# A change to a kernel

A Trainium2 kernel in raw Bass. Each change is traced through the code before it is run; then its result is given, and at the end why.

## The inputs

The reference program's inputs, by name, type and shape:

~~~text
x: float32 [16, 64, 512]
ctx_4096: float32 [16, 64, 512]
pos_BxS2: int32 [16, 64]
mask_BxSxS2_ik0: int32 [16, 64, 64]
L0_xattn_Wq: float32 [64, 64]
L0_xattn_bq: float32 [64]
L0_xattn_Wk: float32 [64, 64]
L0_xattn_bk: float32 [64]
L0_xattn_Wv: float32 [64, 64]
L0_xattn_bv: float32 [64]
L0_xattn_Wo: float32 [64, 64]
L0_xattn_bo: float32 [64]
L0_ffn_Wg: float32 [1376, 512]
L0_ffn_Wu: float32 [1376, 512]
L0_ffn_Wd: float32 [512, 1376]
L0_ffn_ag: float32 [1376]
L0_ffn_au: float32 [1376]
L0_ffn_ad: float32 [512]
L1_xattn_Wq: float32 [512, 4096]
L1_xattn_Wk: float32 [512, 1024]
L1_xattn_Wv: float32 [512, 1024]
L1_xattn_Wo: float32 [4096, 512]
L1_ffn_gate_w: float32 [512, 8]
L1_ffn_expert_w: float32 [8, 512, 512]
~~~

## The kernel

This version passes the check below. Parts that the changes do not touch are left out, as marked.

~~~python
from contextlib import ExitStack
import concourse.bass as bass
import numpy as np
from concourse import mybir
F32 = mybir.dt.float32
F32R = mybir.dt.float32r
I32 = mybir.dt.int32
U32 = mybir.dt.uint32
ALU = mybir.AluOpType
ACT = mybir.ActivationFunctionType
AX_X = mybir.AxisListType.X
P = 128
BATCH, SEQ, E = 16, 64, 512
TT = BATCH * SEQ // P
EC = E // P
EPS = 1e-5
WH, WD, WIN = 8, 8, 16
BLK = 16
KEYS = 2 * BLK
# ... lines 20 to 22 left out
INTER = 1376
IT = -(-INTER // P)
# ... lines 25 to 28 left out
EXPERTS = 8
C_ID, C_HM, C_HH, C_BAND, C_IOTA, C_END = np.cumsum([0, P, WH, WH // 2, KEYS, EXPERTS]).tolist()
# ... lines 31 to 45 left out
def live(n, total):
    return not isinstance(n, int) or 0 <= n < total
# ... lines 48 to 62 left out
def allocator(nc, stack):
    def sb(name, shape, dt=F32):
        return stack.enter_context(nc.sbuf_tensor(name, shape, dt))
    def sem(name):
        return stack.enter_context(nc.semaphore(name))
    return sb, sem
def norm_stats(nc, vec, src, tiles, stats, mv, veps, sem_stats, sem_aggr, sem_veps, loaded=None):
    for t in tiles:
        if loaded:
            vec.wait_ge(loaded[t], 16)
        nc.vector.bn_stats(stats[:, t, :], src[:, t, :]).then_inc(sem_stats, 1)
    for t in tiles:
        vec.wait_ge(sem_stats, t + 1)
        nc.vector.bn_aggr(mv[:, t, :], stats[:, t, :]).then_inc(sem_aggr, 1)
# ... lines 77 to 139 stand in the diff
    FIRST = 2
    with ExitStack() as st:
        sb, sem = allocator(nc, st)
        ident = sh.const[:, C_ID:C_HM]
        hm = sh.const[:, C_HM:C_HH]
        hh4 = sh.const[:, C_HH:C_BAND]
# ... lines 146 to 152 stand in the diff
        qp = sb("wa_qp", [P, E])
        qx = sb("wa_qx", [P, 2, E // BLK, WH, BLK])
        kp = sb("wa_kp", [P, 2, PAD + E + PAD])
        vp = sb("wa_vp", [P, 2, PAD + E + PAD])
        sm = sb("wa_sm", [P, 4, 2 * 2 * 4, KEYS])
        mx, su, rc = (sb("wa_" + x, [P, 4, 16]) for x in ("mx", "su", "rc"))
# ... lines 159 to 161 left out
        SC = sh.PS[:, 0:2, 0:256]
        OH = sh.PS[:, 2:6, 0:2 * HH * BLK]
        CT = [sh.PS[:, 2, :], sh.PS[:, 3, :]]
# ... lines 165 to 172 stand in the diff
        S = {x: sem("wa_" + x) for x in names}
# ... lines 174 to 189 stand in the diff
                    ctx = sh.CTX[:, bass.ds(t, 1), :].rearrange("p a e -> p (a e)")
                    nc.tensor.matmul(PJ, wT[:, which, :], ctx, start=True, stop=True).then_inc(done, 1)
                def step(n, u, t):
                    q = u % 4
                    if live(t + 1, TT):
# ... lines 195 to 200 stand in the diff
                        if q == 1:
                            pe.wait_ge(S["q_biased"], t + 2)
                            project_context(t + 1, 1, S["k_mm"])
# ... lines 204 to 209 stand in the diff
                        if c >= 2:
                            pe.wait_ge(S["ct_lo"], c - 1)
                        for k in range(EC):
# ... lines 213 to 220 left out
                    if live(m, UNITS):
                        slot, qm = w // 4, w % 4
# ... lines 223 to 231 left out
                    if live(n, UNITS):
                        for g in range(2):
                            for i in range(4):
                                for b2 in range(2):
                                    rows = slice(b2 * SEQ, (b2 + 1) * SEQ)
# ... lines 237 to 259 left out
                    if live(m, UNITS):
                        for g in range(2):
                            for quarter in range(4):
                                for i in range(4):
                                    rows = slice(i * KEYS, (i + 1) * KEYS)
                                    chan = slice(quarter * 32, (quarter + 1) * 32)
                                    b2, half = quarter // 2, quarter % 2
# ... lines 267 to 273 left out
            def _(vec):
                def statistics(k, tiles):
                    norm_stats(nc, vec, sh.X, tiles, stats, mv, veps, S["stats"], S["aggr"], S["veps"], x_loaded)
                    some = slice(tiles[0], tiles[-1] + 1)
                    vec.wait_ge(S["std"], k)
                    nc.vector.reciprocal(rstd[:, some], std[:, some]).then_inc(S["rstd"], 1)
# ... lines 280 to 288 stand in the diff
                    one = bass.ds(t, 1)
                    nc.vector.tensor_scalar(xn[:, slot:slot + 1, :], sh.X[:, one, :], mv[:, one, 0], rstd[:, one],
                                            ALU.subtract, ALU.mult).then_inc(S["normed"], 1)
                def add_bias(t, which, mm, dst, ready):
                    vec.wait_ge(S[mm], t + 1)
# ... lines 294 to 299 stand in the diff
                    if isinstance(n, int) and n == 0:
                        statistics(2, range(FIRST, TT))
                    if isinstance(n, int) and c < TT:
                        vec.wait_ge(S["ct_hi"], c + 1)
                        tok = slice(c * P, (c + 1) * P)
# ... lines 305 to 310 stand in the diff
                    if live(t + 1, TT):
                        if q == 0:
                            if not isinstance(t, int) or t >= 0:
# ... lines 314 to 317 left out
                        if q == 2:
                            if not isinstance(t, int) or t >= 1:
                                vec.wait_ge(S["vt_mm"], 4 * t)
# ... lines 321 to 332 stand in the diff
                        if not isinstance(n, int) or m >= 2:
                            vec.wait_ge(S["oh_mm"], m - 1)
                        nc.vector.transpose(pt[:, w % 2, :, :, :].rearrange("p b g x -> p (b g x)"),
# ... lines 336 to 350 left out
                    if live(m, UNITS):
# ... lines 352 to 355 left out
                        for h in range(HH):
                            part = OH[:, :, h * 2 * BLK:(h + 1) * 2 * BLK]
                            if h == 0:
                                nc.vector.tensor_scalar(own, part, hh4[:, h:h + 1], None, ALU.mult).then_inc(S["selected"], 1)
                            else:
                                vec.wait_ge(S["selected"], (HH - 1) * m + h)
                                nc.vector.scalar_tensor_tensor(own, part, hh4[:, h:h + 1], own, ALU.mult,
                                                               ALU.add).then_inc(S["selected" if h < HH - 1 else "oh_copied"], 1)
# ... lines 364 to 373 stand in the diff
                    if live(m, UNITS):
                        gp.wait_ge(S["maxed"], m + 1)
# ... lines 376 to 384 left out
                    if live(n, UNITS):
                        gp.wait_ge(S["keyed"], n + 1)
                        s = sm[:, u % 4, :, :]
                        nc.gpsimd.tensor_tensor(s, s, band.unsqueeze(1).broadcast_to([P, 16, KEYS]),
                                                ALU.add).then_inc(S["banded"], 1)
# ... lines 390 to 403 stand in the diff
                    nc.scalar.activation(std[:, some], veps[:, some], ACT.Sqrt).then_inc(S["std"], 1)
                deviations(1, range(FIRST))
                act.wait_ge(S["const_loaded"], 16)
                def step(n, u, t):
                    q, slot = u % 4, u // 4
# ... lines 409 to 416 left out
                    if live(m, UNITS):
# ... lines 418 to 420 left out
                        nc.scalar.activation(vt[:, (u - 3) % 2, :, :].rearrange("p g x -> p (g x)"), VT,
                                             ACT.Copy).then_inc(S["vt_copied"], 1)
                    m, w = n - 1, (u - 1) % 4
# ... lines 424 to 429 stand in the diff
                            if not isinstance(t, int) or t >= 1:
                                act.wait_ge(S["sc_mm"], 4 * t)
                        for h in range(3 * q - 3, min(3 * q, WH)):
                            last = nc.scalar.activation(qx[:, 1 - slot, :, h, :], qp[:].rearrange("p (k t) -> p k t", t=BLK),
                                                        ACT.Copy, scale=hm[:, h:h + 1])
# ... lines 435 to 492 stand in the diff
                    for c in range(EC):
                        if raw is draw:
# ... lines 495 to 499 left out
                def inner(out, wT, slot, half, w):
                    tok = slice(half * HALF, (half + 1) * HALF)
# ... lines 502 to 506 left out
                def down(i, slot, tiles, w):
                    for t in tiles:
                        if not isinstance(i, int) or 8 * i + t >= 4:
                            pe.wait_ge(S["added"], 8 * i + (t - 3))
                        tok = slice(t * P, (t + 1) * P)
                        mm3(nc, D[:, t % 4, :], hh[:w, slot, tok], hl[:w, slot, tok],
                            dT[0][:w, slot, :], dT[1][:w, slot, :], True, True).then_inc(S["d_mm"], 1)
                def step(s, u, j):
# ... lines 515 to 526 stand in the diff
                            pe.wait_ge(S["silu"], 2 * i)
                        inner(G, gT, 1 - u, 0, width(i)).then_inc(S["g_mm"], 1)
                    if live(o, IT):
                        pe.wait_ge(S["h_split"], 2 * o + 2)
# ... lines 531 to 541 left out
                    if live(o, IT):
                        down(o, u, (2, 3), width(o))
                    if live(i, IT):
# ... lines 545 to 550 stand in the diff
                    if live(i, IT):
                        pe.wait_ge(S["gated"], 2 * i + 1)
                        inner(U, uT, 1 - u, 1, width(i)).then_inc(S["u_mm"], 1)
                    if live(o, IT):
                        down(o, u, (6, 7), width(o))
# ... lines 556 to 567 stand in the diff
                        act.wait_ge(S["gated"], 2 * i + half - 1)
                    act.wait_ge(S["columns"], i + 1)
                    nc.scalar.activation(sg[:w, half, :], G[:w, :], ACT.Silu, scale=column).then_inc(S["silu"], 1)
                def h_high(i, slot, half, w):
                    act.wait_ge(S["gated"], 2 * i + half + 1)
                    if not isinstance(i, int) or i >= 2:
# ... lines 574 to 582 stand in the diff
                    if live(i, IT):
                        a = col[:width(i), 1 - u, 0:1]
                        silu(i, 0, width(i), a)
                    if live(s, IT):
                        high(T[1], uT, u, width(s), (S["u_tr"], s + 1), "u_hi",
# ... lines 588 to 606 stand in the diff
                    vec.wait_ge(S["silu"], 2 * i + half + 1)
                    if not isinstance(i, int) or i >= 1:
                        vec.wait_ge(S["h_split"], 2 * i + half - 1)
                    nc.vector.scalar_tensor_tensor(hf[:w, half, :], U[:w, :], column, sg[:w, half, :],
                                                   ALU.mult, ALU.mult).then_inc(S["gated"], 1)
# ... lines 612 to 621 stand in the diff
                        add_down(o, (0, 1))
                    if live(s, IT):
                        low(T[1], uT, u, width(s), (S["u_hi"], s + 1), "u_split")
                    if live(i, IT):
                        a = col[:width(i), 1 - u, 1:2]
                        gate(i, 0, width(i), a)
# ... lines 628 to 634 stand in the diff
                        gate(i, 1, width(i), a)
# ... lines 636 to 652 stand in the diff
                    nc.gpsimd.tensor_tensor(hl[:w, slot, tok], hf[:w, half, :], hh[:w, slot, tok].bitcast(F32),
                                            ALU.subtract).then_inc(S["h_split"], 1)
                def step(s, u, j):
# ... lines 656 to 666 stand in the diff
    AHEAD = 8
    STEPS = (-AHEAD, 8, UNITS - AHEAD, UNITS + 4, 16, TT)
    QC = GRP * HD
    KVC = 2 * HD
    with ExitStack() as st:
        sb, sem = allocator(nc, st)
        ident = sh.const[:, C_ID:C_HM]
# ... lines 674 to 698 left out
        S = {x: sem("ca_" + x) for x in names}
# ... lines 700 to 703 left out
        with nc.Block() as block:
            @block.sync
            def _(sp):
# ... lines 707 to 740 left out
            def _(pe):
                def step(n, u, g):
                    past = not isinstance(n, int)
# ... lines 744 to 755 left out
                    if live(n, UNITS):
# ... lines 757 to 762 left out
                        tok = slice(t * P, (t + 1) * P)
# ... lines 764 to 886 left out
                        nc.vector.tensor_tensor(x, x, O, ALU.add).then_inc(S["added"], 1)
# ... lines 888 to 945 left out
def routed_ffn(nc, sh, d):
# ... lines 947 to 949 left out
    with ExitStack() as st:
        sb, sem = allocator(nc, st)
# ... lines 952 to 954 left out
        graw = sb("rf_graw", [P, EC, EXPERTS])
# ... lines 956 to 965 left out
        D = sh.PS[:, 4:8, :]
        names = ("loaded0 loaded1 g_loaded g_hi g_split lg_mm lg_copied top_done at_done w_hi w_split d_mm added "
                 "chain exped stored").split()
        S = {x: sem("rf_" + x) for x in names}
        with nc.Block() as block:
            @block.sync
            def _(sp):
                def load(e, slot):
                    src = d["experts"][bass.ds(e, 1), :, :].rearrange("a (c p) o -> p (a c) o", p=P)
                    sp.dma_start(raw[:, slot, :, :], src).then_inc(S[f"loaded{slot}"], 16)
                sp.dma_start(graw[:], d["gate_w"].rearrange("(c p) e -> p c e", p=P)).then_inc(S["g_loaded"], 16)
                load(0, 0)
                load(1, 1)
                with sp.Fori(1, EXPERTS // 2) as j:
                    for u in range(2):
                        sp.wait_ge(S["w_split"], 8 * j + (4 * u - 4))
                        load(2 * j + u, u)
                for t in range(TT):
                    sp.wait_ge(S["added"], UNITS - TT + t + 1)
                    sp.dma_start(d["out"][2 * t:2 * t + 2, :, :].rearrange("b s e -> (b s) e"),
                                 sh.X[:, t, :]).then_inc(S["stored"], 16)
                sp.wait_ge(S["stored"], 16 * TT)
            @block.tensor
            def _(pe):
                pe.wait_ge(S["g_split"], 1)
                for t in range(TT):
                    tok = slice(t * P, (t + 1) * P)
                    for c in range(EC):
                        last = mm3(nc, LG[:, t * EXPERTS:(t + 1) * EXPERTS], sh.NTh[:, c, tok], sh.NTl[:, c, tok],
                                   gw[0][:, c, :], gw[1][:, c, :], c == 0, c == EC - 1)
                last.then_inc(S["lg_mm"], 1)
                def step(n, u, e):
                    if live(n, UNITS):
                        t, par = u % TT, u // TT
                        if t == 0:
                            pe.wait_ge(S["w_split"], 4 * e + 4)
                        if not isinstance(n, int) or n >= 4:
                            pe.wait_ge(S["added"], n - 3)
                        tok = slice(t * P, (t + 1) * P)
                        for c in range(EC):
                            last = mm3(nc, D[:, t % 4, :], sh.NTh[:, c, tok], sh.NTl[:, c, tok],
                                       w[0][:, par, c, :], w[1][:, par, c, :], c == 0, c == EC - 1)
                        last.then_inc(S["d_mm"], 1)
                pipeline(pe, step, *STEPS)
            @block.scalar
            def _(act):
                act.wait_ge(S["g_loaded"], 16)
                nc.scalar.activation(gw[0][:], graw[:], ACT.Copy).then_inc(S["g_hi"], 1)
                def step(n, u, e):
                    p, par = u % TT, (u // TT + 1) % 2
                    if live(n + AHEAD, UNITS) and p < EC:
                        if p == 0:
                            first = 16 * ((n + AHEAD) // (2 * TT)) + 16 if isinstance(n, int) else None
                            if isinstance(n, int):
                                act.wait_ge(S[f"loaded{par}"], first)
                            else:
                                act.wait_ge(S[f"loaded{par}"], 8 * e + (24 - 8 * par))
                            if not isinstance(n, int) or n >= TT:
                                act.wait_ge(S["d_mm"], TT * e)
                        nc.scalar.activation(w[0][:, par, p, :], raw[:, par, p, :], ACT.Copy).then_inc(S["w_hi"], 1)
                    if isinstance(n, int) and n == -2:
                        act.wait_ge(S["chain"], 1)
                        nc.scalar.activation(e2[:], e2[:], ACT.Exp).then_inc(S["exped"], 1)
                pipeline(act, step, *STEPS)
            @block.gpsimd
            def _(gp):
                def step(n, u, e):
                    p, par = u % TT, (u // TT + 1) % 2
                    if live(n + AHEAD, UNITS) and p < EC:
                        gp.wait_ge(S["w_hi"], 4 * e + (p + 5))
                        nc.gpsimd.tensor_tensor(w[1][:, par, p, :], raw[:, par, p, :], w[0][:, par, p, :].bitcast(F32),
                                                ALU.subtract).then_inc(S["w_split"], 1)
                pipeline(gp, step, *STEPS)
            @block.vector
            def _(vec):
                vec.wait_ge(S["g_hi"], 1)
                nc.vector.tensor_tensor(gw[1][:], graw[:], gw[0][:].bitcast(F32), ALU.subtract).then_inc(S["g_split"], 1)
# ... lines 1043 to 1075 left out
def two_layers_kernel(nc, d):
    with ExitStack() as st:
        sh = Shared()
        sh.X = st.enter_context(nc.sbuf_tensor("X", [P, TT, E], F32))
        sh.const = st.enter_context(nc.sbuf_tensor("const", [P, C_END], F32))
# ... lines 1081 to 1093 stand in the diff
          "L0_xattn_Wv": "L0_Wv", "L0_xattn_bv": "L0_bv", "L0_xattn_Wo": "L0_Wo", "L0_xattn_bo": "L0_bo",
          "L0_ffn_Wg": "L0_Wg", "L0_ffn_Wu": "L0_Wu", "L0_ffn_Wd": "L0_Wd",
          "L0_ffn_ag": "L0_ag", "L0_ffn_au": "L0_au", "L0_ffn_ad": "L0_ad",
# ... lines 1097 to 1113 left out
~~~

## The check

Each version is built for the chip and then run in the instruction-level simulator with its race detector on. The run must end, and the outputs must be finite and agree with the reference within bounds. A version can fail by a data race, a semaphore race, a deadlock, NaN or inf, wrong values, a read of memory that it has not written, or a refusal by the build. The simulator fills memory that was never written with NaN and refuses most reads of bytes that still belong to an earlier tile.

## Change 1, to the kernel above

~~~diff
--- before.py
+++ after.py
@@ -77,63 +77,101 @@
     vec.wait_ge(sem_aggr, tiles[-1] + 1)
     some = slice(tiles[0], tiles[-1] + 1)
     nc.vector.tensor_scalar(veps[:, some], mv[:, some, 1], EPS, None, ALU.add).then_inc(sem_veps, 1)
-def transpose_rows(nc, sh, name, src, hi, lo, norm):
+class NormedRows:
+    @staticmethod
+    def buffers(sb):
+        return [sb("norm_" + name, [P, 2] + more) for name, more in
+                (("stats", [6]), ("mv", [2]), ("veps", []), ("std", []), ("rstd", []), ("xn", [E]), ("spare", []))]
+    def __init__(self, nc, sh, st, name):
+        sem = allocator(nc, st)[1]
+        self.nc, self.sh = nc, sh
+        self.stats, self.mv, self.veps, self.std, self.rstd, self.xn, self.spare = sh.norm_buffers
+        (self.counted, self.aggregated, self.eps_added, self.rooted, self.inverted, self.normed, self.transposed,
+         self.high_done, self.low_done) = (sem(name + x) for x in
+                                           ("_counted", "_aggregated", "_eps_added", "_rooted", "_inverted",
+                                            "_normed", "_transposed", "_high", "_low"))
+    def give_credits(self, gp):
+        self.nc.gpsimd.memset(self.spare[:, 0:1], 0.0).then_inc(self.transposed, 2)
+        self.nc.gpsimd.memset(self.spare[:, 1:2], 0.0).then_inc(self.low_done, 1)
+    def await_credits(self, vec):
+        vec.wait_ge(self.transposed, 2)
+        vec.wait_ge(self.low_done, 1)
+    def count(self, vec, t, slot):
+        self.nc.vector.bn_stats(self.stats[:, slot, :], self.sh.X[:, bass.ds(t, 1), :].rearrange("p a e -> p (a e)")
+                                ).then_inc(self.counted, 1)
+    def await_count(self, vec, t):
+        vec.wait_ge(self.counted, t + 1)
+        vec.wait_ge(self.transposed, t + 1)
+    def aggregate(self, vec, t, slot):
+        one = slice(slot, slot + 1)
+        self.nc.vector.bn_aggr(self.mv[:, slot, :], self.stats[:, slot, :]).then_inc(self.aggregated, 1)
+        vec.wait_ge(self.aggregated, t + 1)
+        self.nc.vector.tensor_scalar(self.veps[:, one], self.mv[:, one, 1], EPS, None, ALU.add).then_inc(self.eps_added, 1)
+    def root(self, act, t, slot):
+        one = slice(slot, slot + 1)
+        act.wait_ge(self.eps_added, t + 1)
+        self.nc.scalar.activation(self.std[:, one], self.veps[:, one], ACT.Sqrt).then_inc(self.rooted, 1)
+    def normalise(self, vec, t, slot):
+        one = slice(slot, slot + 1)
+        vec.wait_ge(self.rooted, t + 1)
+        self.nc.vector.reciprocal(self.rstd[:, one], self.std[:, one]).then_inc(self.inverted, 1)
+        vec.wait_ge(self.inverted, t + 1)
+        self.nc.vector.tensor_scalar(self.xn[:, one, :], self.sh.X[:, bass.ds(t, 1), :], self.mv[:, one, 0],
+                                     self.rstd[:, one], ALU.subtract, ALU.mult).then_inc(self.normed, 1)
+    def transpose(self, pe, t, slot, bank):
+        pe.wait_ge(self.normed, t + 1)
+        for c in range(EC):
+            last = self.nc.tensor.transpose(bank[:, c * P:(c + 1) * P], self.xn[:, slot, c * P:(c + 1) * P],
+                                            self.sh.const[:, C_ID:C_HM])
+        last.then_inc(self.transposed, 1)
+    def high(self, act, t, bank):
+        act.wait_ge(self.transposed, t + 3)
+        self.nc.scalar.activation(self.sh.NTh[:, :, t * P:(t + 1) * P], bank.rearrange("p (c n) -> p c n", c=EC),
+                                  ACT.Copy).then_inc(self.high_done, 1)
+    def high_by_vector(self, vec, t, bank):
+        vec.wait_ge(self.transposed, t + 3)
+        self.nc.vector.tensor_copy(self.sh.NTh[:, :, bass.ds(t * P, P)], bank.rearrange("p (c n) -> p c n", c=EC)
+                                   ).then_inc(self.high_done, 1)
+    def low(self, vec, t, bank):
+        vec.wait_ge(self.high_done, t + 1)
+        tok = bass.ds(t * P, P)
+        self.nc.vector.tensor_tensor(self.sh.NTl[:, :, tok], bank.rearrange("p (c n) -> p c n", c=EC),
+                                     self.sh.NTh[:, :, tok].bitcast(F32), ALU.subtract).then_inc(self.low_done, 1)
+def transpose_rows(nc, sh, name):
     with ExitStack() as st:
-        sb, sem = allocator(nc, st)
-        stats = sb(name + "_stats", [P, TT, 6])
-        mv = sb(name + "_mv", [P, TT, 2])
-        veps = sb(name + "_veps", [P, TT])
-        std = sb(name + "_std", [P, TT])
-        rstd = sb(name + "_rstd", [P, TT])
-        xn = sb(name + "_xn", [P, 2, E])
-        s_stats, s_aggr, s_veps, s_std, s_rstd = (sem(name + x) for x in ("_s", "_a", "_v", "_d", "_r"))
-        normed, transposed, hi_done, lo_done = (sem(name + x) for x in ("_normed", "_tr", "_hi", "_lo"))
-        ident = sh.const[:, C_ID:C_HM]
+        norm = NormedRows(nc, sh, st, name)
+        banks = [sh.PS[:, 0, :], sh.PS[:, 1, :]]
         with nc.Block() as block:
+            @block.gpsimd
+            def _(gp):
+                norm.give_credits(gp)
             @block.vector
             def _(vec):
-                if norm:
-                    norm_stats(nc, vec, src, range(TT), stats, mv, veps, s_stats, s_aggr, s_veps)
-                    vec.wait_ge(s_std, 1)
-                    nc.vector.reciprocal(rstd[:], std[:]).then_inc(s_rstd, 1)
-                    vec.wait_ge(s_rstd, 1)
-                def normalise(t):
+                norm.await_credits(vec)
+                for t in range(TT + 2):
+                    if t < TT:
+                        norm.count(vec, t, t % 2)
+                    if 1 <= t <= TT:
+                        norm.normalise(vec, t - 1, (t - 1) % 2)
+                    if t < TT:
+                        norm.await_count(vec, t)
+                        norm.aggregate(vec, t, t % 2)
                     if t >= 2:
-                        vec.wait_ge(transposed, t - 1)
-                    nc.vector.tensor_scalar(xn[:, t % 2, :], src[:, t, :], mv[:, t, 0:1], rstd[:, t:t + 1],
-                                            ALU.subtract, ALU.mult).then_inc(normed, 1)
-                if norm:
-                    normalise(0)
-                for t in range(TT):
-                    if norm and t + 1 < TT:
-                        normalise(t + 1)
-                    vec.wait_ge(hi_done, t + 1)
-                    tok = slice(t * P, (t + 1) * P)
-                    nc.vector.tensor_tensor(lo[:, :, tok],
-                                            sh.PS[:, t % 2, :].rearrange("p (c n) -> p c n", c=EC),
-                                            hi[:, :, tok].bitcast(F32), ALU.subtract).then_inc(lo_done, 1)
+                        norm.low(vec, t - 2, banks[t % 2])
             @block.scalar
             def _(act):
-                if norm:
-                    act.wait_ge(s_veps, 1)
-                    nc.scalar.activation(std[:], veps[:], ACT.Sqrt).then_inc(s_std, 1)
-                for t in range(TT):
-                    act.wait_ge(transposed, t + 1)
-                    nc.scalar.activation(hi[:, :, t * P:(t + 1) * P],
-                                         sh.PS[:, t % 2, :].rearrange("p (c n) -> p c n", c=EC),
-                                         ACT.Copy).then_inc(hi_done, 1)
+                for t in range(TT + 1):
+                    if t < TT:
+                        norm.root(act, t, t % 2)
+                    if t >= 1:
+                        norm.high(act, t - 1, banks[(t - 1) % 2])
             @block.tensor
             def _(pe):
                 for t in range(TT):
-                    if norm:
-                        pe.wait_ge(normed, t + 1)
                     if t >= 2:
-                        pe.wait_ge(lo_done, t - 1)
-                    for c in range(EC):
-                        rows = (xn[:, t % 2, :] if norm else src[:, t, :])[:, c * P:(c + 1) * P]
-                        last = nc.tensor.transpose(sh.PS[:, t % 2, c * P:(c + 1) * P], rows, ident)
-                    last.then_inc(transposed, 1)
-def window_attention(nc, sh, d):
+                        pe.wait_ge(norm.low_done, t)
+                    norm.transpose(pe, t, t % 2, banks[t % 2])
+def window_attention(nc, sh, d, norm, ffn):
     UNITS = TT * UNITS_PER_TILE
     STEPS = (-4, 8, 24, UNITS + 6, 8, UNITS_PER_TILE)
     HH = WH // 2
@@ -146,7 +184,8 @@
         band = sh.const[:, C_BAND:C_IOTA]
         stats, mv = sb("wa_stats", [P, TT, 6]), sb("wa_mv", [P, TT, 2])
         veps, std, rstd = sb("wa_veps", [P, TT]), sb("wa_std", [P, TT]), sb("wa_rstd", [P, TT])
-        wrow = sb("wa_wrow", [P, 4, P])
+        wrow = sb("wa_wrow", [SEQ, 4, SEQ])
+        brow = sb("wa_brow", [4, SEQ])
         wT = sb("wa_wT", [P, 4, P])
         bias = sb("wa_bias", [P, 4])
         xn = sb("wa_xn", [P, 2, E])
@@ -165,8 +204,8 @@
         VT = sh.PS[:, 6, 0:256]
         AO = sh.PS[:, 6, 256:256 + UNIT_T]
         PJ = sh.PS[:, 7, :]
-        x_loaded = [sem(f"wa_x{t}") for t in range(TT)]
-        ctx_loaded = [sem(f"wa_ctx{t}") for t in range(TT)]
+        LOADS = ((0, FIRST), (FIRST, TT))
+        x_loaded, ctx_loaded = ([part for a, b in LOADS for part in [sem(f"wa_{x}{a}")] * (b - a)] for x in ("x", "ctx"))
         names = ("const_loaded loaded zeroed padded ct_tr ct_hi ct_lo w_tr w_ready stats aggr veps std rstd normed "
                  "q_mm k_mm v_mm q_biased q_ready k_ready v_ready sc_mm keyed banded maxed subbed exped summed recip probs "
                  "rowed vt_mm vt_copied oh_mm selected oh_copied ao_mm x_added").split()
@@ -174,16 +213,27 @@
         with nc.Block() as block:
             @block.sync
             def _(sp):
-                for t in range(TT):
-                    for dst, name, done in ((sh.X, "x", x_loaded), (sh.CTX, "ctx", ctx_loaded)):
-                        sp.dma_start(dst[:, t, :],
-                                     d[name][2 * t:2 * t + 2, :, :].rearrange("b s e -> (b s) e")).then_inc(done[t], 16)
+                def load(dst, name, done, a, b):
+                    sp.dma_start(dst[:, a:b, :], d[name][2 * a:2 * b, :, :].rearrange("(t b) s e -> (b s) t e", b=2)
+                                 ).then_inc(done[a], 16)
+                load(sh.X, "x", x_loaded, *LOADS[0])
+                sp.dma_start(sh.const[:], d["consts"]).then_inc(S["const_loaded"], 16)
+                for i, w in enumerate(("Wq", "Wk", "Wv", "Wo")):
+                    sp.dma_start(wrow[:, i, :], d["L0_" + w]).then_inc(S["loaded"], 16)
+                    sp.dma_start(brow[i:i + 1, :], d["L0_b" + w[1]].rearrange("(a c) -> a c", a=1)).then_inc(S["loaded"], 16)
+                load(sh.CTX, "ctx", ctx_loaded, *LOADS[0])
+                load(sh.X, "x", x_loaded, *LOADS[1])
+                load(sh.CTX, "ctx", ctx_loaded, *LOADS[1])
+                ffn.first_loads(sp)
             @block.tensor
             def _(pe):
                 pe.wait_ge(S["const_loaded"], 16)
-                pe.wait_ge(S["loaded"], 256)
-                for i in range(4):
-                    last = nc.tensor.transpose(PJ[:, i * P:(i + 1) * P], wrow[:, i, :], ident)
+                pe.wait_ge(S["loaded"], 128)
+                for b2 in range(2):
+                    half = slice(b2 * SEQ, (b2 + 1) * SEQ)
+                    for i in range(4):
+                        nc.tensor.matmul(PJ[half, i * SEQ:(i + 1) * SEQ], wrow[:, i, :], ident[:SEQ, :SEQ], start=True, stop=True)
+                    last = nc.tensor.matmul(PJ[half, 4 * SEQ:4 * SEQ + 4], brow[:], ident[:4, :4], start=True, stop=True)
                 last.then_inc(S["w_tr"], 1)
                 pe.wait_ge(S["w_ready"], 1)
                 def project_context(t, which, done):
@@ -195,6 +245,8 @@
                         if q == 0:
                             if not isinstance(t, int) or t >= 0:
                                 pe.wait_ge(S["v_ready"], t + 1)
+                            if not isinstance(t, int) or t >= 2:
+                                pe.wait_ge(norm.low_done, t - 1)
                             pe.wait_ge(S["normed"], t + 2)
                             nc.tensor.matmul(PJ, wT[:, 0, :], xn[:, (u // 4 + 1) % 2, :],
                                              start=True, stop=True).then_inc(S["q_mm"], 1)
@@ -204,6 +256,12 @@
                         if q == 2:
                             pe.wait_ge(S["k_ready"], t + 2)
                             project_context(t + 1, 2, S["v_mm"])
+                    if q == 3 and live(t - 2, TT - 1):
+                        if live(t + 1, TT):
+                            pe.wait_ge(S["v_ready"], t + 2)
+                        else:
+                            pe.wait_ge(norm.low_done, t - 1)
+                        norm.transpose(pe, t - 2, u // 4, PJ)
                     c = n + 4
                     if isinstance(n, int) and c < TT:
                         pe.wait_ge(ctx_loaded[c], 16)
@@ -280,9 +338,12 @@
                     vec.wait_ge(S["rstd"], k)
                 statistics(1, range(FIRST))
                 vec.wait_ge(S["const_loaded"], 16)
-                vec.wait_ge(S["loaded"], 256)
                 vec.wait_ge(S["w_tr"], 1)
-                nc.vector.tensor_copy(wT[:].rearrange("p a b -> p (a b)"), PJ).then_inc(S["w_ready"], 1)
+                vec.wait_ge(S["zeroed"], 1)
+                for b2 in range(2):
+                    half = slice(b2 * SEQ, (b2 + 1) * SEQ)
+                    nc.vector.tensor_copy(wT[half, :, half], PJ[half, 0:4 * SEQ].rearrange("p (i c) -> p i c", i=4))
+                nc.vector.tensor_copy(bias[:], PJ[:, 4 * SEQ:4 * SEQ + 4]).then_inc(S["w_ready"], 1)
                 def normalise(t, slot):
                     if not isinstance(t, int) or t >= 2:
                         vec.wait_ge(S["q_mm"], t - 1)
@@ -294,6 +355,7 @@
                     nc.vector.tensor_scalar(dst, PJ, bias[:, which:which + 1], None, ALU.add).then_inc(S[ready], 1)
                 normalise(0, 0)
                 vec.wait_ge(S["padded"], 4)
+                vec.wait_ge(S["w_ready"], 1)
                 def step(n, u, t):
                     q, slot = u % 4, u // 4
                     c = n + 4
@@ -305,6 +367,8 @@
                         nc.vector.tensor_tensor(sh.CTl[:, :, tok], CT[c % 2].rearrange("p (c n) -> p c n", c=EC),
                                                 sh.CTh[:, :, tok].bitcast(F32), ALU.subtract).then_inc(S["ct_lo"], 1)
                     m, w = n - 1, (u - 1) % 4
+                    if q == 1 and live(t - 2, TT - 1):
+                        vec.wait_ge(S["x_added"], 4 * t - 4)
                     if live(m, UNITS):
                         vec.wait_ge(S["banded"], m + 1)
                         nc.vector.reduce_max(mx[:, w, :], sm[:, w, :, :], AX_X).then_inc(S["maxed"], 1)
@@ -321,12 +385,22 @@
                             add_bias(t + 1, 2, "v_mm", vp[:, 1 - slot, PAD:PAD + E], "v_ready")
                     if q == 3 and live(t + 2, TT) and (not isinstance(t, int) or t >= -1):
                         normalise(t + 2, slot)
+                    if q == 1 and live(t - 2, TT - 1):
+                        norm.count(vec, t - 2, slot)
+                        norm.await_count(vec, t - 2)
+                    if q == 2 and live(t - 2, TT - 1):
+                        norm.normalise(vec, t - 2, slot)
+                    if q == 3 and live(t - 2, TT - 1):
+                        norm.high_by_vector(vec, t - 2, PJ)
+                        norm.low(vec, t - 2, PJ)
                     m, w = n - 2, (u - 2) % 4
                     if live(m, UNITS):
                         vec.wait_ge(S["exped"], m + 1)
                         nc.vector.reduce_sum(su[:, w, :], sm[:, w, :, :], AX_X).then_inc(S["summed"], 1)
                         vec.wait_ge(S["summed"], m + 1)
                         nc.vector.reciprocal(rc[:, w, :], su[:, w, :]).then_inc(S["recip"], 1)
+                    if q == 1 and live(t - 2, TT - 1):
+                        norm.aggregate(vec, t - 2, slot)
                     m, w = n - 3, (u - 3) % 4
                     if live(m, UNITS):
                         vec.wait_ge(S["probs"], m + 1)
@@ -364,10 +438,12 @@
                 pipeline(vec, step, *STEPS)
             @block.gpsimd
             def _(gp):
-                nc.gpsimd.memset(wrow[:], 0.0).then_inc(S["zeroed"], 1)
+                nc.gpsimd.memset(wT[:], 0.0).then_inc(S["zeroed"], 1)
+                nc.gpsimd.memset(ffn.agu[:], 0.0).then_inc(ffn.agu_zeroed, 1)
                 for padded in (kp, vp):
                     nc.gpsimd.memset(padded[:, :, 0:PAD], 0.0).then_inc(S["padded"], 1)
                     nc.gpsimd.memset(padded[:, :, PAD + E:], 0.0).then_inc(S["padded"], 1)
+                norm.give_credits(gp)
                 gp.wait_ge(S["const_loaded"], 16)
                 def step(n, u, t):
                     m, w = n - 1, (u - 1) % 4
@@ -390,14 +466,6 @@
                 pipeline(gp, step, *STEPS)
             @block.scalar
             def _(act):
-                act.dma_start(sh.const[:], d["consts"]).then_inc(S["const_loaded"], 16)
-                act.wait_ge(S["zeroed"], 1)
-                for i, w in enumerate(("Wq", "Wk", "Wv", "Wo")):
-                    for b in range(2):
-                        half = slice(b * SEQ, (b + 1) * SEQ)
-                        act.dma_start(wrow[half, i, half], d["L0_" + w]).then_inc(S["loaded"], 16)
-                        act.dma_start(bias[half, i:i + 1],
-                                      d["L0_b" + w[1]].rearrange("(p a) -> p a", a=1)).then_inc(S["loaded"], 16)
                 def deviations(k, tiles):
                     some = slice(tiles[0], tiles[-1] + 1)
                     act.wait_ge(S["veps"], k)
@@ -424,6 +492,8 @@
                     if live(m, UNITS):
                         act.wait_ge(S["subbed"], m + 1)
                         nc.scalar.activation(sm[:, w, :, :], sm[:, w, :, :], ACT.Exp, scale=WD ** -0.5).then_inc(S["exped"], 1)
+                    if q == 1 and live(t - 2, TT - 1):
+                        norm.root(act, t - 2, slot)
                     if q >= 1 and live(t + 1, TT):
                         if q == 1:
                             act.wait_ge(S["q_biased"], t + 2)
@@ -435,58 +505,64 @@
                         if q == 3:
                             last.then_inc(S["q_ready"], 1)
                 pipeline(act, step, *STEPS)
-def gated_ffn(nc, sh, d):
+def width(i):
+    return INTER - (IT - 1) * P if isinstance(i, int) and i == IT - 1 else P
+class GatedInputs:
+    def __init__(self, nc, st, d):
+        sb, sem = allocator(nc, st)
+        self.d = d
+        self.graw, self.uraw = (sb("ff_" + x, [P, 2, E]) for x in ("graw", "uraw"))
+        self.draw = sb("ff_draw", [P, 2, EC, P])
+        self.agu = sb("ff_agu", [P, IT, 2])
+        self.ad = sb("ff_ad", [P, E])
+        self.loaded = [sem("ff_loaded0"), sem("ff_loaded1")]
+        self.agu_zeroed, self.scales = sem("ff_agu_zeroed"), sem("ff_scales")
+    def load(self, sp, i, slot):
+        w, done = width(i), self.loaded[slot]
+        rows = bass.ds(i * P, w)
+        sp.dma_start(self.graw[:w, slot, :], self.d["L0_Wg"][rows, :]).then_inc(done, 16)
+        sp.dma_start(self.uraw[:w, slot, :], self.d["L0_Wu"][rows, :]).then_inc(done, 16)
+        sp.dma_start(self.draw[:, slot, :, :w],
+                     self.d["L0_Wd"].rearrange("(c p) i -> p c i", p=P)[:, :, rows]).then_inc(done, 16)
+    def first_loads(self, sp):
+        full = IT - 1
+        self.load(sp, 0, 0)
+        self.load(sp, 1, 1)
+        sp.wait_ge(self.agu_zeroed, 1)
+        for name, dst in (("L0_ag", self.agu[:, :, 0]), ("L0_au", self.agu[:, :, 1])):
+            sp.dma_start(dst[:, 0:full], self.d[name][0:full * P].rearrange("(i p) -> p i", p=P),
+                         allow_slow_non_contiguous=True).then_inc(self.scales, 16)
+            sp.dma_start(dst[:width(full), full:IT], self.d[name][full * P:INTER].rearrange("(p a) -> p a", a=1),
+                         allow_slow_non_contiguous=True).then_inc(self.scales, 16)
+        sp.dma_start(self.ad[:], self.d["L0_ad"].partition_broadcast(P)).then_inc(self.scales, 16)
+def gated_ffn(nc, sh, d, norm, ffn):
     HALF = TT * P // 2
     STEPS = (0, 4, 10, IT + 2, 2, 2)
     with ExitStack() as st:
         sb, sem = allocator(nc, st)
         ident = sh.const[:, C_ID:C_HM]
-        graw, uraw = (sb("ff_" + x, [P, 2, E]) for x in ("graw", "uraw"))
-        draw = sb("ff_draw", [P, 2, EC, P])
+        graw, uraw, draw = ffn.graw, ffn.uraw, ffn.draw
         gT, uT, dT = ([sb(f"ff_{x}T{part}", [P, 2, E], F32R) for part in ("h", "l")] for x in "gud")
-        agu = sb("ff_agu", [P, IT, 2])
         col = sb("ff_col", [P, 2, 2])
-        ad = sb("ff_ad", [P, E])
+        dad = sb("ff_dad", [P, E])
         sg = sb("ff_sg", [P, 2, HALF])
         hf = sb("ff_hf", [P, 2, HALF])
         hh, hl = (sb("ff_h" + x, [P, 2, 2 * HALF], F32R) for x in "hl")
-        F = sb("ff_F", [P, TT, E])
         T = [sh.PS[:, 0, :], sh.PS[:, 1, :]]
         G, U = sh.PS[:, 2, :], sh.PS[:, 3, :]
         D = sh.PS[:, 4:8, :]
-        names = ("loaded0 loaded1 scales zeroed agu_zeroed columns g_tr u_tr d_tr g_hi u_hi d_hi g_split u_split d_split "
-                 "g_mm u_mm silu gated h_hi h_split d_mm added scaled").split()
+        names = ("columns d_scaled g_tr u_tr d_tr g_hi u_hi d_hi g_split u_split d_split "
+                 "g_mm u_mm silu gated h_hi h_split d_mm added").split()
         S = {x: sem("ff_" + x) for x in names}
-        def width(i):
-            return INTER - (IT - 1) * P if isinstance(i, int) and i == IT - 1 else P
         with nc.Block() as block:
             @block.sync
             def _(sp):
-                def load(i, slot):
-                    w = width(i)
-                    done = S[f"loaded{slot}"]
-                    rows = bass.ds(i * P, w)
-                    sp.dma_start(graw[:w, slot, :], d["L0_Wg"][rows, :]).then_inc(done, 16)
-                    sp.dma_start(uraw[:w, slot, :], d["L0_Wu"][rows, :]).then_inc(done, 16)
-                    sp.dma_start(draw[:, slot, :, :w],
-                                 d["L0_Wd"].rearrange("(c p) i -> p c i", p=P)[:, :, rows]).then_inc(done, 16)
-                load(0, 0)
-                load(1, 1)
-                full = IT - 1
-                sp.wait_ge(S["agu_zeroed"], 1)
-                for name, dst in (("L0_ag", agu[:, :, 0]), ("L0_au", agu[:, :, 1])):
-                    sp.dma_start(dst[:, 0:full], d[name][0:full * P].rearrange("(i p) -> p i", p=P),
-                                 allow_slow_non_contiguous=True).then_inc(S["scales"], 16)
-                    sp.dma_start(dst[:width(full), full:IT],
-                                 d[name][full * P:INTER].rearrange("(p a) -> p a", a=1),
-                                 allow_slow_non_contiguous=True).then_inc(S["scales"], 16)
-                sp.dma_start(ad[:], d["L0_ad"].partition_broadcast(P)).then_inc(S["scales"], 16)
                 with sp.Fori(0, 4) as i:
                     for u in range(2):
                         sp.wait_ge(S["d_tr"], 2 * i + u + 1)
-                        load(2 * i + u + 2, u)
+                        ffn.load(sp, 2 * i + u + 2, u)
                 sp.wait_ge(S["d_tr"], IT - 2)
-                load(IT - 1, (IT - 1) % 2)
+                ffn.load(sp, IT - 1, (IT - 1) % 2)
             @block.tensor
             def _(pe):
                 def transposes(bank, raw, slot, w, done):
@@ -515,12 +591,14 @@
                     i, o = s - 1, s - 2
                     past = not isinstance(s, int)
                     if live(s, IT):
-                        pe.wait_ge(S[f"loaded{u}"], 48 * j + 48)
+                        pe.wait_ge(ffn.loaded[u], 48 * j + 48)
                         if past or s >= 2:
-                            pe.wait_ge(S["d_split"], s - 1)
+                            pe.wait_ge(S["d_scaled"], s - 1)
                         elif s == 1:
                             pe.wait_ge(S["g_split"], 1)
                         transposes(T[0], graw, u, width(s), "g_tr")
+                    if isinstance(i, int) and i == 0:
+                        norm.transpose(pe, TT - 1, (TT - 1) % 2, D[:, 3, :])
                     if live(i, IT):
                         pe.wait_ge(S["g_split"], i + 1)
                         if past or i >= 1:
@@ -545,6 +623,8 @@
                         pe.wait_ge(S["g_split"], min(s + 1, IT) if isinstance(s, int) else s + 1)
                         transposes(T[0], draw, 1 - u, width(i), "d_tr")
                         pe.wait_ge(S["silu"], 2 * i + 1)
+                        if isinstance(i, int) and i == 0:
+                            pe.wait_ge(norm.low_done, TT + 1)
                         inner(G, gT, 1 - u, 1, width(i)).then_inc(S["g_mm"], 1)
                     if live(o, IT):
                         down(o, u, (4, 5), width(o))
@@ -556,12 +636,12 @@
                 pipeline(pe, step, *STEPS)
             @block.scalar
             def _(act):
-                def high(bank, wT, slot, w, tr, done, free, rows=P):
+                def high(bank, wT, slot, w, tr, done, free):
                     act.wait_ge(*tr)
                     if free:
                         act.wait_ge(*free)
                     src, dst = bank.rearrange("p (c n) -> p c n", c=EC), wT[0][:, slot, :].rearrange("p (c n) -> p c n", c=EC)
-                    nc.scalar.activation(dst[:rows, :, :w], src[:rows, :, :w], ACT.Copy).then_inc(S[done], 1)
+                    nc.scalar.activation(dst[:, :, :w], src[:, :, :w], ACT.Copy).then_inc(S[done], 1)
                 def silu(i, half, w, column):
                     act.wait_ge(S["g_mm"], 2 * i + half + 1)
                     if not isinstance(i, int) or i >= 1:
@@ -574,9 +654,12 @@
                         act.wait_ge(S["d_mm"], 8 * i - 8)
                     nc.scalar.activation(hh[:w, slot, half * HALF:(half + 1) * HALF], hf[:w, half, :],
                                          ACT.Copy).then_inc(S["h_hi"], 1)
+                norm.root(act, TT - 1, (TT - 1) % 2)
                 def step(s, u, j):
                     i = s - 1
                     past = not isinstance(s, int)
+                    if isinstance(i, int) and i == 0:
+                        norm.high(act, TT - 1, D[:, 3, :])
                     if live(s, IT):
                         high(T[0], gT, u, width(s), (S["g_tr"], s + 1), "g_hi",
                              (S["g_mm"], 2 * s - 2) if past or s >= 2 else None)
@@ -588,19 +671,24 @@
                              (S["u_mm"], 2 * s - 2) if past or s >= 2 else None)
                     if live(i, IT):
                         h_high(i, 1 - u, 0, width(i))
-                        high(T[0], dT, 1 - u, P, (S["d_tr"], i + 1), "d_hi",
-                             (S["d_mm"], 8 * i - 8) if past or i >= 2 else None, width(i))
+                        act.wait_ge(S["d_scaled"], i + 1)
+                        if past or i >= 2:
+                            act.wait_ge(S["d_mm"], 8 * i - 8)
+                        nc.scalar.activation(dT[0][:width(i), 1 - u, :], dad[:width(i), :], ACT.Copy).then_inc(S["d_hi"], 1)
                         silu(i, 1, width(i), a)
                         h_high(i, 1 - u, 1, width(i))
                 pipeline(act, step, *STEPS)
             @block.vector
             def _(vec):
-                vec.wait_ge(S["scales"], 80)
-                vec.wait_ge(S["zeroed"], 1)
-                def low(bank, wT, slot, w, hi, done, rows=P):
+                vec.wait_ge(ffn.scales, 80)
+                norm.count(vec, TT - 1, (TT - 1) % 2)
+                norm.await_count(vec, TT - 1)
+                norm.aggregate(vec, TT - 1, (TT - 1) % 2)
+                norm.normalise(vec, TT - 1, (TT - 1) % 2)
+                def low(bank, wT, slot, w, hi, done):
                     vec.wait_ge(*hi)
-                    src = bank.rearrange("p (c n) -> p c n", c=EC)[:rows, :, :w]
-                    hi_part, dst = (x[:, slot, :].rearrange("p (c n) -> p c n", c=EC)[:rows, :, :w] for x in wT)
+                    src = bank.rearrange("p (c n) -> p c n", c=EC)[:, :, :w]
+                    hi_part, dst = (x[:, slot, :].rearrange("p (c n) -> p c n", c=EC)[:, :, :w] for x in wT)
                     nc.vector.tensor_tensor(dst, src, hi_part.bitcast(F32), ALU.subtract).then_inc(S[done], 1)
                 def gate(i, half, w, column):
                     vec.wait_ge(S["u_mm"], 2 * i + half + 1)
@@ -612,10 +700,12 @@
                 def add_down(o, tiles):
                     for t in tiles:
                         vec.wait_ge(S["d_mm"], 8 * o + t + 1)
-                        nc.vector.tensor_tensor(F[:, t, :], F[:, t, :], D[:, t % 4, :], ALU.add).then_inc(S["added"], 1)
+                        nc.vector.tensor_tensor(sh.X[:, t, :], sh.X[:, t, :], D[:, t % 4, :], ALU.add).then_inc(S["added"], 1)
                 def step(s, u, j):
                     i, o = s - 1, s - 2
                     past = not isinstance(s, int)
+                    if isinstance(i, int) and i == 0:
+                        norm.low(vec, TT - 1, D[:, 3, :])
                     if live(s, IT):
                         low(T[0], gT, u, width(s), (S["g_hi"], s + 1), "g_split")
                     if live(o, IT):
@@ -628,7 +718,11 @@
                     if live(o, IT):
                         add_down(o, (2, 3))
                     if live(i, IT):
-                        low(T[0], dT, 1 - u, P, (S["d_hi"], i + 1), "d_split", width(i))
+                        vec.wait_ge(S["d_tr"], i + 1)
+                        if past or i >= 1:
+                            vec.wait_ge(S["d_split"], i)
+                        nc.vector.tensor_tensor(dad[:width(i), :], T[0][:width(i), :], ffn.ad[:width(i), :],
+                                                ALU.mult).then_inc(S["d_scaled"], 1)
                     if live(o, IT):
                         add_down(o, (4, 5))
                     if live(i, IT):
@@ -636,17 +730,9 @@
                     if live(o, IT):
                         add_down(o, (6, 7))
                 pipeline(vec, step, *STEPS)
-                for t in range(TT):
-                    vec.wait_ge(S["added"], 8 * (IT - 1) + t + 1)
-                    nc.vector.tensor_tensor(F[:, t, :], F[:, t, :], ad[:], ALU.mult).then_inc(S["scaled"], 1)
-                for t in range(TT):
-                    vec.wait_ge(S["scaled"], t + 1)
-                    nc.vector.tensor_tensor(sh.X[:, t, :], sh.X[:, t, :], F[:, t, :], ALU.add)
             @block.gpsimd
             def _(gp):
-                nc.gpsimd.memset(F[:], 0.0).then_inc(S["zeroed"], 1)
-                nc.gpsimd.memset(agu[:], 0.0).then_inc(S["agu_zeroed"], 1)
-                gp.wait_ge(S["scales"], 80)
+                gp.wait_ge(ffn.scales, 80)
                 def h_low(i, slot, half, w):
                     gp.wait_ge(S["h_hi"], 2 * i + half + 1)
                     tok = slice(half * HALF, (half + 1) * HALF)
@@ -656,11 +742,15 @@
                     if live(s, IT):
                         if not isinstance(s, int) or s >= 2:
                             gp.wait_ge(S["gated"], 2 * s - 2)
-                        nc.gpsimd.tensor_copy(col[:, u, :], agu[:, bass.ds(s, 1), :].rearrange("p a b -> p (a b)")
+                        nc.gpsimd.tensor_copy(col[:, u, :], ffn.agu[:, bass.ds(s, 1), :].rearrange("p a b -> p (a b)")
                                               ).then_inc(S["columns"], 1)
                     if live(s - 1, IT):
-                        h_low(s - 1, 1 - u, 0, width(s - 1))
-                        h_low(s - 1, 1 - u, 1, width(s - 1))
+                        w = width(s - 1)
+                        h_low(s - 1, 1 - u, 0, w)
+                        gp.wait_ge(S["d_hi"], s)
+                        nc.gpsimd.tensor_tensor(dT[1][:w, 1 - u, :], dad[:w, :], dT[0][:w, 1 - u, :].bitcast(F32),
+                                                ALU.subtract).then_inc(S["d_split"], 1)
+                        h_low(s - 1, 1 - u, 1, w)
                 pipeline(gp, step, *STEPS)
 def cross_attention(nc, sh, d):
     UNITS = KVH * TT
@@ -1081,13 +1171,15 @@
         sh.PS = st.enter_context(nc.psum_tensor("PS", [P, 8, 512], F32))
         sh.NTh, sh.NTl, sh.CTh, sh.CTl = (
             st.enter_context(nc.sbuf_tensor(x, [P, EC, TT * P], F32R)) for x in ("NTh", "NTl", "CTh", "CTl"))
-        with nc.sbuf_tensor("CTX", [P, TT, E], F32) as sh.CTX:
-            window_attention(nc, sh, d)
-            transpose_rows(nc, sh, "t1", sh.X, sh.NTh, sh.NTl, True)
-        gated_ffn(nc, sh, d)
-        transpose_rows(nc, sh, "t2", sh.X, sh.NTh, sh.NTl, True)
+        sh.norm_buffers = NormedRows.buffers(allocator(nc, st)[0])
+        with ExitStack() as early:
+            norm, ffn = NormedRows(nc, sh, early, "n1"), GatedInputs(nc, early, d)
+            with nc.sbuf_tensor("CTX", [P, TT, E], F32) as sh.CTX:
+                window_attention(nc, sh, d, norm, ffn)
+            gated_ffn(nc, sh, d, norm, ffn)
+        transpose_rows(nc, sh, "t2")
         cross_attention(nc, sh, d)
-        transpose_rows(nc, sh, "t3", sh.X, sh.NTh, sh.NTl, True)
+        transpose_rows(nc, sh, "t3")
         routed_ffn(nc, sh, d)
 INPUTS = {"x": "x", "ctx_4096": "ctx", "pos_BxS2": "pos", "mask_BxSxS2_ik0": "mask",
           "L0_xattn_Wq": "L0_Wq", "L0_xattn_bq": "L0_bq", "L0_xattn_Wk": "L0_Wk", "L0_xattn_bk": "L0_bk",
~~~

### Trace

1. Hunks in order.
- `NormedRows`: two-slot buffers and nine semaphores, with credits of 2 on `transposed` and 1 on `low_done`. `transpose_rows` is rebuilt on it over banks 0 and 1.
- Window attention: `wrow` shrinks to [64,4,64], `brow` [4,64] is new, and `x_loaded`/`ctx_loaded` become two semaphores each.
- Weights are transposed by matmul into PJ (bank 7). `wT` is zeroed by gpsimd and filled by vector.
- Tiles 0 to 6 are normalised inside the window pipeline through PJ.
- `GatedInputs` holds the FFN loads, issued early. `gated_ffn` normalises tile 7 through D bank 3, scales the down weights into `dad`, moves `d_split` to gpsimd, drops F and adds into X.
- Top level: shared norm buffers and an early stack around CTX.

2. Loads. `done[a]` is incremented at a=0 and a=2, and `[sem(...)] * (b - a)` makes every tile of a part name the same semaphore, so `loaded[t] >= 16` means one whole DMA. Source view `(b s) t e` is [128, b-a, 512], matching `dst[:, a:b, :]`. The weight DMAs number 4 × 2 × 16 = 128, as PE waits.

3. Weights. The matmul gives `wrow[:, i, :].T` on partitions 0–63 and 64–127, and `brow.T` in columns 256–259. Is `wT` unwritten off the diagonal? `memset(wT[:], 0.0)` followed by `vec.wait_ge(S["zeroed"], 1)` covers it. The increment sits on the last vector copy, and the Trainium skill's PSUM page gives VectorE a strict FIFO queue. `bias` is written before `w_ready`, and vector waits `w_ready` before `step`. The removed `loaded` wait on vector is carried through `w_tr`.

4. Credits. Could `transposed >= 1` for tile 0 be met by PE? PE's first transpose needs `normed >= 1`, which follows that wait, so only the credit meets it. For `low_done`, PE at t=2, q=0 waits for t-1 = 1. Tile 0's low follows PE's q=3 transpose, so again only the credit can meet it. In `transpose_rows` PE does not wait at t=0, but vector calls `await_credits` before any low.

5. Window slots. At t the tile is k=t-2 and slot is t%2 = k%2. `await_count` asks `transposed >= k+1`, that is 2 + (k-1): tile k-2 has left `xn`, and its `mv` and `rstd` reads are over through `normed`. `std` is rewritten by `root` after `eps_added`, which vector issues after waiting `inverted` for k-2.

6. PJ sharing. At t=2 the order is q, k, v matmuls, then the norm transpose. The next q matmul waits `low_done >= t-1`: at t=3 that is 2, the credit and tile 0. A middle trip, t=5, waits 4: credit plus tiles 0–2. At q=3 PE waits `v_ready >= t+2`. At t=7, with no projection, it waits `low_done >= 6` (tiles 0–4), and at t=8 `>= 7` (tiles 0–5). Every reader of bank 7 is finished before the next write.

7. Does the interleaving deadlock? Vector's q=1 aggregate feeds ACT's q=1 `root`; vector's q=2 `normalise` waits `rooted`; PE's q=3 transpose waits `normed`; vector's q=3 copy waits `transposed >= k+3`. On PE the transpose stands before that step's other unit work, and its `v_ready` comes from vector's q=2. No cycle shows in the printed lines.

8. `vec.wait_ge(S["x_added"], 4 * t - 4)` stands at step 4t+1 and needs unit 4t-5, six steps back. Is its increment issued earlier? The line that increments `x_added` is left out. If vector added unit n-6 later in this same step, it would wait on itself; the printed lines do not show that. The pipeline end `UNITS + 6` leaves room for such an offset, so this stays an open risk without a finding. The count, 4(k+1), is otherwise the right one for tile k.

9. `transpose_rows`. At trip t vector counts t, normalises t-1, waits `transposed >= t+1` (tiles up to t-2), aggregates t and lows t-2. PE for tile t waits `low_done >= t`, lows 0..t-2, freeing its bank. ACT roots t and then does high t-1. At t=9 vector lows tile 7, whose high ACT does at its trip 8. The chain advances.

10. Tile 7. `transposed` stands at 9, so `await_count`'s 8 holds. PE's s=1 transpose makes it 10 = 7+3, ACT does the high, and vector's low makes `low_done` 9. Does half 1 read NT early? `pe.wait_ge(norm.low_done, TT + 1)` precedes the half-1 G matmul, and U half 1 follows on PE. Half 0 needs tiles 0–3 only. The first `down` into D bank 3 comes at s=2, after that wait.

11. `dad`. Vector waits `d_tr >= i+1` and `d_split >= i`. ACT waits `d_scaled >= i+1`, then gpsimd waits `d_hi >= i+1` and increments `d_split`. Thus ACT's and gpsimd's reads of i-1 precede the next write. Slot reuse of `dT` is held by `d_mm >= 8i-8`, and gpsimd inherits it through `d_hi`. T[0] is now read only by vector, so `d_scaled >= s-1` suffices.

12. Was the replaced `d_split` wait needed by `down(o)`? PE waits `h_split >= 2*o + 2`. The second `h_low` is issued after the `d_split` subtraction on gpsimd, whose queue the skill's PSUM page calls strict FIFO. That page's companion GPSIMD text warns that consecutive instructions do not synchronise cores for a reader on gpsimd; here PE waits on completion, each core having finished its share in order. For o=10 at s=12 the old T[0] wait was absent too.

13. X accumulation. The add for (o,t) waits `d_mm >= 8o+t+1`; PE's matching `down` waited `added >= 8o+t-3`, covering (o-1,t). Tile 7's norm reads end before `normed`, ahead of any add. Scaling weight columns by `ad` equals scaling D's columns.

14. FFN inputs. `agu` is zeroed in the window block and `first_loads` waits `agu_zeroed`; five DMAs give 80, which vector and gpsimd both await. Loads 0 and 1, then 2–9 and 10 (slot 0, width 96), keep 48 per load. The buffers lie outside CTX, so CTX's release does not touch them. Space grows by about 18 KiB in the window phase; the full total cannot be formed.

15. Weighing. No printed line yields a fault. The riskiest new access is the norm transpose into PJ, closed by `pe.wait_ge(S["v_ready"], t + 2)` and `pe.wait_ge(norm.low_done, t - 1)`. The remaining doubt is the unseen place of the `x_added` increment, which would make a deadlock. The forecast is a pass.

Verdict before the run: it passes the check (chance of passing: 75 in 100).

### Result

The version passed the check.

## Why change 1 passed

A near version failed with a semaphore race:

~~~text
SemaphoreRace: DVE (I-4707) increments semaphore 183:t2_low from 2 to 3 and is not ordered after PE (I-4811)'s wait for it >= 2, which can be met by Pool (I-4665) (incremented it to 1) and also by this update: on hardware the wait may pass after either.
~~~

From that version to this one:

~~~diff
--- before.py
+++ after.py
@@ -94,4 +94,7 @@
         self.nc.gpsimd.memset(self.spare[:, 0:1], 0.0).then_inc(self.transposed, 2)
         self.nc.gpsimd.memset(self.spare[:, 1:2], 0.0).then_inc(self.low_done, 1)
+    def await_credits(self, vec):
+        vec.wait_ge(self.transposed, 2)
+        vec.wait_ge(self.low_done, 1)
     def count(self, vec, t, slot):
         self.nc.vector.bn_stats(self.stats[:, slot, :], self.sh.X[:, bass.ds(t, 1), :].rearrange("p a e -> p (a e)")
@@ -145,4 +148,5 @@
             @block.vector
             def _(vec):
+                norm.await_credits(vec)
                 for t in range(TT + 2):
                     if t < TT:
~~~

The easiest place to break is `low_done` in `transpose_rows`, which both Pool and vector increment. PE does not wait on it at t=0 or t=1; at t=2 it runs `pe.wait_ge(norm.low_done, t)`, meant as the Pool credit plus tile 0's low. Tile 1's low does not depend on that wait, because both banks start free.

`norm.await_credits(vec)` makes vector wait for the credit before any low. The value 2 then always comes from tile 0's low.

The near version lacks that call. `await_count` still ordered the `transposed` credit, but the `low_done` credit sits on a separate, later memset. The message fits: Pool raised `t2_low` to 1, and a DVE update from 2 to 3, by count tile 1's low, could also meet PE's wait for 2. The deciding rule is that an increment which a wait did not count, but which could also meet it, must be ordered after that wait or after the increments that the wait counted. In the near version tile 1's low is ordered after neither PE's wait nor the Pool credit.

By count, 2 from tiles 0 and 1 would still include tile 0, so an early bank overwrite does not follow; chip behaviour was not run.

In window attention no such call is needed: at t=2 PE's `pe.wait_ge(norm.low_done, t - 1)` takes the credit before tile 0's transpose, and so before its low.

The trace in hindsight. Step 4 decided it: it names both uses of the credits and closes `transpose_rows` with `await_credits` before any low. It does not spell out that PE's wait for 2 at t=2 would otherwise be ambiguous; step 9 gives that wait's count.

One sentence is too broad: step 11 says T[0] is now read only by vector, which holds for the down transposes alone, since ACT still reads the gate transposes there in `high(T[0], gT, u, ...)`; its conclusion on `d_scaled` stands. The counts hold: 128 for the weights, 9 then 10 on `transposed`, and 9 on `low_done` for tile 7.

Step 8 left `x_added` open because its increment is not printed, and step 7 relied on the printed lines only. The pass settles both for the simulator, as it does the space total that step 14 could not form.

To carry over. When a semaphore gets initial credits from one engine and later increments from another, check that each increment which a wait does not count is ordered after that wait or after the increments that it counts, the credit included. Here it is enough that the second engine waits for the credit, directly or through a chain, before its first increment. A wait on another semaphore's earlier credit does not cover it.
